# A change to a kernel

A Trainium2 kernel in raw Bass for eight cores. Each change is traced through the code before it is run; then its result is given, and at the end why.

## The inputs

From the reference program:

~~~python
kernel_name = 'mk_prb_d1_jaxref_1024_5067e7'
def setup_inputs(seed: int = 0):
    np.random.seed(seed)
    _w = jnp.asarray
    def _L0_attn_setup():
        import jax, jax.numpy as jnp
        import numpy as np
        B, S, D = (4, 2048, 1024)
        H, K = (16, 64)
        EPS = 0.001
        key = jax.random.key(seed)
        ks = jax.random.split(key, 11)
        s = 0.02
        return {'x': jax.random.normal(ks[0], (B, S, D), jnp.float32), 'Wq': jax.random.normal(ks[1], (D, H, K), jnp.float32) * s, 'bq': jnp.zeros((H, K), jnp.float32), 'Wk': jax.random.normal(ks[2], (D, H, K), jnp.float32) * s, 'bk': jnp.zeros((H, K), jnp.float32), 'Wv': jax.random.normal(ks[3], (D, H, K), jnp.float32) * s, 'bv': jnp.zeros((H, K), jnp.float32), 'Wo': jax.random.normal(ks[4], (H, K, D), jnp.float32) * s, 'bo': jnp.zeros((D,), jnp.float32), 'gamma': jnp.ones((D,), jnp.float32), 'beta': jnp.zeros((D,), jnp.float32)}
    _L0_attn_in = _L0_attn_setup()
    def _L0_ffn_setup():
        import jax, jax.numpy as jnp
        import numpy as np
        FF_DIM = 2048
        TOP_K = 2
        key = jax.random.key(seed)
        k1, k2, k3, k4 = jax.random.split(key, 4)
        B, S, D, E, F = (2, 2048, 1024, 8, FF_DIM)
        std = 0.006
        return {'x': jax.random.normal(k1, (B, S, D), dtype=jnp.float32), 'gate_w': jax.random.normal(k2, (D, E), dtype=jnp.float32) * 0.02, 'gate_up_w': jax.random.normal(k3, (E, D, 2 * F), dtype=jnp.float32) * std, 'down_w': jax.random.normal(k4, (E, F, D), dtype=jnp.float32) * std}
    _L0_ffn_in = _L0_ffn_setup()
    _d = {
        "L0_attn_x": _L0_attn_in["x"],
        "L0_attn_Wq": _L0_attn_in["Wq"],
        "L0_attn_bq": _L0_attn_in["bq"],
        "L0_attn_Wk": _L0_attn_in["Wk"],
        "L0_attn_bk": _L0_attn_in["bk"],
        "L0_attn_Wv": _L0_attn_in["Wv"],
        "L0_attn_bv": _L0_attn_in["bv"],
        "L0_attn_Wo": _L0_attn_in["Wo"],
        "L0_attn_bo": _L0_attn_in["bo"],
        "L0_attn_gamma": _L0_attn_in["gamma"],
        "L0_attn_beta": _L0_attn_in["beta"],
        "L0_ffn_gate_w": _L0_ffn_in["gate_w"],
        "L0_ffn_gate_up_w": _L0_ffn_in["gate_up_w"],
        "L0_ffn_down_w": _L0_ffn_in["down_w"],
    }
    _x0 = _d["L0_attn_x"]
    _d["L0_attn_x"] = jax.random.normal(jax.random.fold_in(jax.random.key(seed), 1), (2, 8192, 1024), dtype=_x0.dtype)
    del _x0
    return _d
~~~

## The kernel

This version passes the check below. Parts that the changes do not touch are left out, as marked.

~~~python
import numpy as np
from contextlib import ExitStack
import concourse.bass as bass
import concourse.mybir as mybir
from concourse.bass_utils import run_bass_kernel_spmd
F32 = mybir.dt.float32
BF16 = mybir.dt.bfloat16
I32 = mybir.dt.int32
U8 = mybir.dt.uint8
AF = mybir.ActivationFunctionType
ALU = mybir.AluOpType
AX = mybir.AxisListType
D = 1024
DC = 8
EXPERTS = 8
FF = 2048
FC = 16
EXP_BIAS = -20.0
S = 8192
Q = 2048
NT = S // 128
TQ = Q // 128
NCH = S // 512
OCH = Q // 512
NP = 8
NQB = Q // 512
KC = S // 128
STEPS = NQB * KC
NSTEP = NP * STEPS
BT = 256
NBK = (2 * Q + EXPERTS * (BT - 1)) // BT
NJ = Q // BT
NPIECE = 12
NRING = 12
PAST_END = 65536.0
NPC = 12 * EXPERTS
RC_J, RC_B, RC_P = 0, EXPERTS * NJ, EXPERTS * NJ + NBK * EXPERTS
RC_I = RC_P + NPIECE
RC_N = RC_I + EXPERTS
N_RO = 41
def expert_steps():
    st = []
    for b in range(NBK):
        st.append(("gu", b, 0))
        if b:
            st.append(("dn", b - 1, 0))
        st += [("gu", b, u) for u in range(1, 8)]
    return st + [("dn", NBK - 1, 0)]
def weight_pieces():
    out = []
    for kind, b, u in expert_steps():
        out += [(b, u)] if kind == "gu" else [(b, 8 + j) for j in range(4)]
    return out
# ... lines 54 to 62 left out
    at, done = [], 0
# ... lines 64 to 68 left out
SIDE = side_work()
def gen_a(m, q):
    p, c = m // NCH, m % NCH
    if p == 0:
        return c
    return NCH + (NCH + OCH) * (p - 1) + (2 * c + q if c < OCH else OCH + c)
def chunk_loads(m):
    first = NCH + (m - NCH) % 3
    return (m - first) // 3 + 1
def build_program():
    nc = bass.Bass("TRN2", target_bir_lowering=False)
    d_x = nc.dram_tensor("x", [S, D], F32, kind="ExternalInput").ap()
    d_wq = nc.dram_tensor("wq", [NP, 128, D], F32, kind="ExternalInput").ap()
    d_wk = nc.dram_tensor("wk", [NP, 128, D], F32, kind="ExternalInput").ap()
    d_wv = nc.dram_tensor("wv", [NP, 128, D], F32, kind="ExternalInput").ap()
    d_wo = nc.dram_tensor("wo", [128, DC * D], F32, kind="ExternalInput").ap()
    d_bqr = nc.dram_tensor("bq_r", [128, NP], F32, kind="ExternalInput").ap()
    d_bkr = nc.dram_tensor("bk_r", [128, NP], F32, kind="ExternalInput").ap()
    d_bvr = nc.dram_tensor("bv_r", [NP, 128, 128], F32, kind="ExternalInput").ap()
    d_bo = nc.dram_tensor("bo", [1, D], F32, kind="ExternalInput").ap()
    d_gw = nc.dram_tensor("gatew_r", [128, DC * EXPERTS], F32, kind="ExternalInput").ap()
    d_gam = nc.dram_tensor("gamma_rep", [128, D], F32, kind="ExternalInput").ap()
    d_bet = nc.dram_tensor("beta_rep", [128, D], F32, kind="ExternalInput").ap()
    d_gup = nc.dram_tensor("gate_up", [EXPERTS, 128, 32, DC * 128], F32, kind="ExternalInput").ap()
    d_dwn = nc.dram_tensor("down", [EXPERTS, 128, FC * D], F32, kind="ExternalInput").ap()
    d_tri = nc.dram_tensor("tri", [128, 256], F32, kind="ExternalInput").ap()
    d_rc = nc.dram_tensor("rconst", [128, RC_N], F32, kind="ExternalInput").ap()
    d_idn = nc.dram_tensor("ident", [128, 128], F32, kind="ExternalInput").ap()
    d_one = nc.dram_tensor("ones", [1, 128], F32, kind="ExternalInput").ap()
    d_xnT = nc.dram_tensor("xnT", [NCH, 128, DC * 512], BF16, kind="Internal").ap()
    d_wsc = nc.dram_tensor("wsc", [EXPERTS * 128 * NPIECE, 4 * D], BF16, kind="Internal").ap()
    d_xno = nc.dram_tensor("xno", [Q, D], BF16, kind="Internal").ap()
    d_xs = nc.dram_tensor("xs", [NBK * BT, D], BF16, kind="Internal").ap()
    d_y = nc.dram_tensor("y", [NBK * BT, D], F32, kind="Internal").ap()
    d_out = nc.dram_tensor("out", [Q, D], F32, kind="ExternalOutput").ap()
    with ExitStack() as ctx:
        en = ctx.enter_context
        def sb(name, n, dt, parts=128):
            return en(nc.sbuf_tensor(name, [parts, n], dt))
# ... lines 108 to 123 left out
        rden = sb("rden", 8, F32)
        idxa = sb("idxa", TQ, I32)
        idxb = sb("idxb", TQ, I32)
        wta = sb("wta", TQ, F32)
        wtb = sb("wtb", TQ, F32)
        widx = sb("widx", NBK * NPIECE, I32)
        arena = en(nc.sbuf_tensor("arena", [128, 196928], U8))
        abase = nc.lookup_mls(arena).memorylocations[0].addr
        def at(name, n, dt, off):
            return nc.alloc_sbuf_tensor_at(name, [128, n], dt, offset=abase + off)
# ... lines 134 to 156 left out
        prod = at("prod", TQ * EXPERTS, F32, ro + 6144)
# ... lines 158 to 167 left out
        cmpb = at("cmpb", NBK * EXPERTS, F32, ro + 7424)
        tri = at("tri_s", 256, BF16, ro + 8192)
        rcon = at("rcon", RC_N, F32, ro + 8704)
        zero = at("zero", D, BF16, ro + 10240)
        xown = at("xown", 2 * D, BF16, ro + 12288)
        wob = at("wob", DC * D, BF16, 180544)
        yf = at("yf", 2 * D, F32, 0)
# ... lines 175 to 181 left out
        silb = at("silb", 2 * 512, F32, 65856)
        yst = at("yst", 2 * D, F32, 69952)
        ring = at("ring", NRING * 4 * D, BF16, 82240)
        base = at("base", 2 * D, F32, 0)
        yga = at("yga", 2 * D, F32, 8192)
        ygb = at("ygb", 2 * D, F32, 16384)
        psA = en(nc.psum_tensor("psA", [128, 2048], F32))
        psB = en(nc.psum_tensor("psB", [128, 1024], F32))
        psK = en(nc.psum_tensor("psK", [128, 512], F32))
        psV = en(nc.psum_tensor("psV", [128, 512], F32))
        def sem(name):
            return en(nc.semaphore(name))
# ... lines 194 to 205 left out
        d_ow = [sem("d_ow%d" % i) for i in range(2)]
        d_xb = [sem("d_xb%d" % i) for i in range(3)]
        d_w = [sem("d_w%d" % i) for i in range(NRING)]
        d_yw = [sem("d_yw%d" % i) for i in range(2)]
        d_ga = [sem("d_ga%d" % i) for i in range(2)]
        d_gb = [sem("d_gb%d" % i) for i in range(2)]
        d_ba = [sem("d_ba%d" % i) for i in range(2)]
        d_fo = [sem("d_fo%d" % i) for i in range(2)]
        t_tr = sem("t_tr")
        t_k = sem("t_k")
        t_v = sem("t_v")
# ... lines 217 to 236 left out
        a_y = sem("a_y")
# ... lines 238 to 247 left out
        v_ro = sem("v_ro")
# ... lines 249 to 255 left out
        v_out = sem("v_out")
        v_hid = sem("v_hid")
        v_y0 = sem("v_y0")
        v_c1 = sem("v_c1")
        v_cmb = sem("v_cmb")
        acc = [psB[:, 0:512], psB[:, 512:1024], psK[:], psV[:]]
        def xslot(n):
            return xst[:, (n % 12) * D:(n % 12 + 1) * D]
        def xn_tile(n):
            return ctxb[:, n * D:(n + 1) * D] if n < TQ else xnb[:, (n % 3) * D:(n % 3 + 1) * D]
        def chunk(m):
            return xnT[:, (m % 3) * DC * 512:(m % 3 + 1) * DC * 512]
        def chunk3(m):
            return chunk(m).rearrange("p (c n) -> p c n", c=DC)
        def weights(p, which):
            o = ((p % 2) * 3 + which) * D
            return wqkv[:, o:o + D]
        def v_chunk(p, c):
            return vx[p % 2][:].rearrange("p (k h o) -> p k h o", k=KC, h=2)[:, 4 * c:4 * c + 4, :, 0:64]
        def wo_out(t, half):
            if t % 2 == 0:
                return psB[:, half * 512:(half + 1) * 512]
            return (psK if half == 0 else psV)[:]
        def prog_sync(E):
            def load_tile(n):
                if n >= 12:
                    E.wait_ge(a_nm, n - 11)
                E.dma_start(out=xslot(n), in_=d_x[n * 128:(n + 1) * 128, :]).then_inc(d_xl[n % 12], 16)
            def store_chunk(c):
                E.wait_ge(a_ev, 4 * c + 4)
                E.dma_start(out=d_xnT[c], in_=chunk(c)).then_inc(d_st[c % 3], 16)
# ... lines 287 to 292 left out
            for m in range(NCH, NP * NCH):
# ... lines 294 to 296 left out
                if m - 3 < NCH:
                    E.wait_ge(d_st[m % 3], 16 * ((m - 3) // 3 + 1))
                    if m - 3 < OCH:
                        E.wait_ge(t_q, m - 2)
                E.wait_ge(t_k, gen_a(m - 3, 1 if (m - 3) % NCH < OCH and m - 3 >= NCH else 0) + 1)
                E.wait_ge(t_v, m - 2)
                E.dma_start(out=chunk(m), in_=d_xnT[c]).then_inc(d_xt[m % 3], 16)
# ... lines 304 to 314 left out
            def load_block(b):
                E.dma_start_transpose(
                    out=xtb[:, (b % 3) * DC * BT:(b % 3 + 1) * DC * BT].rearrange("p (c n) -> p c n", c=DC),
                    in_=d_xs[b * BT:(b + 1) * BT, :]).then_inc(d_xb[b % 3], 16)
            def store_block(b):
                E.wait_ge(v_y0, b + 1)
                E.dma_start(out=d_y[b * BT:b * BT + 128, :], in_=yst[:, 0:D]).then_inc(d_yw[0], 16)
                E.wait_ge(a_y, b + 1)
                E.dma_start(out=d_y[b * BT + 128:(b + 1) * BT, :], in_=yst[:, D:2 * D]).then_inc(d_yw[1], 16)
            for b in range(NBK):
                if b >= 3:
                    E.wait_ge(t_gu, 8 * (b - 2))
                load_block(b)
                if b >= 2:
                    store_block(b - 2)
            store_block(NBK - 2)
            for i in range(2):
                E.wait_ge(d_ow[i], 16 * TQ // 2)
            for t in range(2):
                E.dma_start(out=base[:, t * D:(t + 1) * D], in_=d_out[t * 128:(t + 1) * 128, :]).then_inc(d_ba[t], 16)
            store_block(NBK - 1)
            for t in range(2, TQ):
                E.wait_ge(d_fo[t % 2], 16 * (t // 2))
                E.dma_start(out=base[:, (t % 2) * D:(t % 2 + 1) * D],
                            in_=d_out[t * 128:(t + 1) * 128, :]).then_inc(d_ba[t % 2], 16)
            for i in range(2):
                E.wait_ge(d_yw[i], 16 * NBK)
                E.wait_ge(d_ga[i], 16 * TQ // 2)
                E.wait_ge(d_gb[i], 16 * TQ // 2)
                E.wait_ge(d_ba[i], 16 * TQ // 2)
                E.wait_ge(d_fo[i], 16 * TQ // 2)
        def prog_gpsimd(E):
            def load_weights(p):
                for i, src in enumerate((d_wq, d_wk, d_wv)):
                    E.dma_start(out=weights(p, i), in_=src[p]).then_inc(d_w0[p % 2], 16)
                E.dma_start(out=bvr[:, (p % 2) * 128:(p % 2 + 1) * 128], in_=d_bvr[p]).then_inc(d_w0[p % 2], 16)
# ... lines 351 to 357 left out
            E.dma_start(out=tri[:], in_=d_tri).then_inc(d_pre, 16)
            E.dma_start(out=rcon[:], in_=d_rc).then_inc(d_pre, 16)
            load_weights(1)
            E.wait_ge(a_nm, TQ)
# ... lines 362 to 365 left out
            E.dma_start(out=d_xs.rearrange("(p n) d -> p n d", p=128),
                        in_=zero[:].unsqueeze(1).to_broadcast([128, NBK * BT // 128, D])).then_inc(d_z, 16)
            E.wait_ge(v_ro, N_RO)
            E.wait_ge(d_xn, 16)
            E.wait_ge(d_z, 16)
            for t in range(TQ):
# ... lines 372 to 376 left out
                for idx in (idxa, idxb):
                    E.indirect_dma_start(
                        out=d_xs, out_offset=bass.IndirectOffsetOnAxis(ap=idx[:, t:t + 1], axis=0),
                        in_=xo, in_offset=None).then_inc(d_sx[t % 2], 16)
            k = 0
            for p in range(NP - 1):
                if p + 2 < NP:
                    E.wait_ge(t_k, gen_a(NCH * p + NCH - 1, 0) + 1)
# ... lines 385 to 406 left out
            def load_piece(i):
                b, pc = pieces[i]
                if i >= NRING:
                    ob, op = pieces[i - NRING]
                    if op < 8:
                        E.wait_ge(t_gu, 8 * ob + op + 1)
                    else:
                        E.wait_ge(t_dp, 4 * ob + op - 8 + 1)
                sl = i % NRING
                E.indirect_dma_start(
                    out=ring[:, sl * 4 * D:(sl + 1) * 4 * D], out_offset=None, in_=d_wsc,
                    in_offset=bass.IndirectOffsetOnAxis(ap=widx[:, b * NPIECE + pc:b * NPIECE + pc + 1], axis=0),
                    bounds_check=last_row, oob_is_err=False).then_inc(d_w[sl], 16)
            for i in range(4):
                E.wait_ge(d_pc[i], 16 * NPC // 4)
# ... lines 422 to 430 left out
            def add_beta(t):
                E.wait_ge(d_o[t % 2], 16 * (t // 2 + 1))
                if t >= 2:
                    E.wait_ge(d_ow[t % 2], 16 * (t // 2))
                E.tensor_tensor(out=outst[:, (t % 2) * D:(t % 2 + 1) * D], in0=xre[:, (t % 2) * D:(t % 2 + 1) * D],
                                in1=betr[:], op=ALU.add).then_inc(g_xb, 1)
            add_beta(0)
            add_beta(1)
            for t in range(TQ):
                E.wait_ge(v_out, t + 1)
                E.dma_start(out=d_out[t * 128:(t + 1) * 128, :],
                            in_=outst[:, (t % 2) * D:(t % 2 + 1) * D]).then_inc(d_ow[t % 2], 16)
                if t + 2 < TQ:
                    add_beta(t + 2)
            for i in range(NRING, len(pieces)):
                load_piece(i)
            for i in range(2):
                E.wait_ge(d_yw[i], 16 * NBK)
            for t in range(TQ):
                if t >= 2:
                    E.wait_ge(v_cmb, t - 1)
                for idx, dst, landed in ((idxa, yga, d_ga), (idxb, ygb, d_gb)):
                    E.indirect_dma_start(
                        out=dst[:, (t % 2) * D:(t % 2 + 1) * D], out_offset=None, in_=d_y,
                        in_offset=bass.IndirectOffsetOnAxis(ap=idx[:, t:t + 1], axis=0)).then_inc(landed[t % 2], 16)
        def prog_tensor(E):
            def transpose_tile(n):
                E.wait_ge(a_nm, n + 1)
                if n >= 2:
                    E.wait_ge(a_ev, n - 1)
                o = (n % 2) * 1024
                for c in range(DC):
                    mm = E.matmul(psA[:, o + c * 128:o + (c + 1) * 128], xn_tile(n)[:, c * 128:(c + 1) * 128], idn[:],
                                  start=(c % 4 == 0), stop=(c % 4 == 3))
                mm.then_inc(t_tr, 1)
            def k_part(p, m, c):
                return E.matmul(psK[:], weights(p, 1)[:, c * 128:(c + 1) * 128], chunk3(m)[:, c, :],
                                start=(c == 0), stop=(c == DC - 1))
            def q_part(p, m, c, ps):
                return E.matmul(ps, weights(p, 0)[:, c * 128:(c + 1) * 128], chunk3(m)[:, c, :],
                                start=(c == 0), stop=(c == DC - 1))
            def v_part(p, m, j, c):
                return E.matmul(psV[:, j * 128:(j + 1) * 128], chunk3(m)[:, c, j * 128:(j + 1) * 128],
                                weights(p, 2)[:, c * 128:(c + 1) * 128],
                                start=(j == 0 and c == 0), stop=(j == 3 and c == DC - 1))
            def first_k(m):
                E.wait_ge(a_ev, 4 * m + 4)
                if m:
                    E.wait_ge(v_k, m)
                for c in range(DC):
                    mm = k_part(0, m, c)
                mm.then_inc(t_k, 1)
            def first_v(m):
                if m:
                    E.wait_ge(v_v, m)
                for j in range(4):
                    for c in range(DC):
                        mm = v_part(0, m, j, c)
                mm.then_inc(t_v, 1)
# ... lines 490 to 606 left out
            def project_out(t):
                E.wait_ge(a_ct, t + 1)
                if t >= 2:
                    E.wait_ge(v_y, t - 1)
                for half in range(2):
                    for c in range(DC):
                        E.matmul(wo_out(t, half), ctxt[:, (t % 2) * D + c * 128:(t % 2) * D + (c + 1) * 128],
                                 wob[:, c * D + half * 512:c * D + half * 512 + 512], start=(c == 0), stop=False)
                    mm = E.matmul(wo_out(t, half), onesb[:], bob[0:1, half * 512:half * 512 + 512],
                                  start=False, stop=True)
                mm.then_inc(t_wo, 1)
# ... lines 618 to 663 left out
        def prog_scalar(E):
            def chunk_rstd(c):
                E.wait_ge(v_ag, 4 * c + 4)
                var = mv[:].rearrange("p (n o) -> p n o", o=2)[:, 4 * c:4 * c + 4, 1]
                E.activation(lnt[:, 4 * c:4 * c + 4], var, AF.Ln, bias=constv[:, 0:1]).then_inc(a_ln, 1)
                E.wait_ge(a_ln, c + 1)
                E.activation(rstd[:, 4 * c:4 * c + 4], lnt[:, 4 * c:4 * c + 4], AF.Exp, scale=-0.5).then_inc(a_rs, 1)
            def normalise(n):
                if n % 4 == 0:
                    E.wait_ge(v_nr, n // 4 + 1)
                if n - 3 >= TQ:
                    E.wait_ge(t_tr, n - 2)
                E.activation(xn_tile(n), xslot(n), AF.Identity, bias=nmr[:, n:n + 1],
                             scale=rstd[:, n:n + 1]).then_inc(a_nm, 1)
            def evacuate_tile(n):
                m = n // 4
                E.wait_ge(t_tr, n + 1)
                if n % 4 == 0 and m >= 3:
                    E.wait_ge(d_st[m % 3], 16 * (m // 3))
                    E.wait_ge(t_k, m - 2)
                    E.wait_ge(t_v, m - 2)
                    E.wait_ge(t_lg, min(m - 2, OCH))
                E.activation(chunk3(m)[:, :, (n % 4) * 128:(n % 4 + 1) * 128],
                             psA[:, (n % 2) * 1024:(n % 2 + 1) * 1024].rearrange("p (c n) -> p c n", c=DC),
                             AF.Copy).then_inc(a_ev, 1)
# ... lines 689 to 700 left out
            for g in range(NSTEP):
                E.wait_ge(t_s, g + 1)
                E.activation(pt[:, (g % 4) * 1024:(g % 4 + 1) * 1024], psA[:, (g % 2) * 1024:(g % 2 + 1) * 1024],
                             AF.Exp, bias=EXP_BIAS, scale=0.125).then_inc(a_exp, 1)
            def evacuate_ctx(t):
                E.wait_ge(t_ct, t + 1)
                if t >= 2:
                    E.wait_ge(t_wo, t - 1)
                else:
                    E.wait_ge(t_pv, NSTEP)
                E.activation(ctxt[:, (t % 2) * D:(t % 2 + 1) * D], psA[:, (t % 2) * 1024:(t % 2 + 1) * 1024],
                             AF.Copy).then_inc(a_ct, 1)
            def normalise_own(t):
                E.wait_ge(d_o[t % 2], 16 * (t // 2 + 1))
                if t >= 2:
                    E.wait_ge(v_out, t - 1)
                E.activation(yf[:, (t % 2) * D:(t % 2 + 1) * D], xre[:, (t % 2) * D:(t % 2 + 1) * D], AF.Identity,
                             bias=nmr[:, t:t + 1], scale=rstd[:, t:t + 1]).then_inc(a_xf, 1)
            def second_rstd(t):
                i = t % 2
                E.wait_ge(v_ag2, t + 1)
                E.activation(lnt2[:, i:i + 1], mv2[:, 2 * i + 1:2 * i + 2], AF.Ln,
                             bias=constv[:, 1:2]).then_inc(a_ln2, 1)
                E.wait_ge(a_ln2, t + 1)
                E.activation(rstd2[:, i:i + 1], lnt2[:, i:i + 1], AF.Exp, scale=-0.5).then_inc(a_rs2, 1)
            evacuate_ctx(0)
            normalise_own(0)
# ... lines 728 to 735 left out
            for kind, b, u in expert_steps():
# ... lines 737 to 742 left out
                                 psA[:, (n % 2) * 1024:(n % 2) * 1024 + 512], AF.Silu).then_inc(a_sil, 1)
                else:
                    E.wait_ge(t_dp, 4 * (b + 1))
                    if b:
                        E.wait_ge(d_yw[1], 16 * b)
                    E.activation(yst[:, D:D + 512], acc[2], AF.Copy)
                    E.activation(yst[:, D + 512:2 * D], acc[3], AF.Copy).then_inc(a_y, 1)
            for t in range(TQ):
                E.wait_ge(v_cmb, t + 1)
                E.dma_start(out=d_out[t * 128:(t + 1) * 128, :],
                            in_=base[:, (t % 2) * D:(t % 2 + 1) * D]).then_inc(d_fo[t % 2], 16)
        def prog_vector(E):
            def tile_stats(n):
                E.wait_ge(d_xl[n % 12], 16 * (n // 12 + 1))
                so = (n % 2) * 12
                E.bn_stats(stats[:, so:so + 6], xslot(n)[:, 0:512])
                E.bn_stats(stats[:, so + 6:so + 12], xslot(n)[:, 512:1024]).then_inc(v_bn, 1)
            def tile_moments(n):
                so = (n % 2) * 12
                E.wait_ge(v_bn, n + 1)
                E.bn_aggr(mv[:, 2 * n:2 * n + 2], stats[:, so:so + 12]).then_inc(v_ag, 1)
            def evacuate_k(m):
                p, c = m // NCH, m % NCH
                E.wait_ge(t_k, gen_a(m, 0) + 1)
                E.tensor_scalar(out=kt[p % 2][:, c * 512:(c + 1) * 512], in0=psK[:], scalar1=bkr[:, p:p + 1],
                                scalar2=None, op0=ALU.add).then_inc(v_k, 1)
            def evacuate_q(m):
                p, c = m // NCH, m % NCH
                E.wait_ge(t_k, gen_a(m, 1) + 1)
                E.tensor_scalar(out=qt_[p % 2][:, c * 512:(c + 1) * 512], in0=psK[:], scalar1=bqr[:, p:p + 1],
                                scalar2=None, op0=ALU.add).then_inc(v_k, 1)
            def evacuate_first_q(c):
                E.wait_ge(t_q, c + 1)
                E.tensor_scalar(out=qt_[0][:, c * 512:(c + 1) * 512], in0=psB[:, 512:1024], scalar1=bqr[:, 0:1],
                                scalar2=None, op0=ALU.add).then_inc(v_q, 1)
            def evacuate_v(m):
                p, c = m // NCH, m % NCH
                E.wait_ge(t_v, m + 1)
                E.tensor_tensor(out=v_chunk(p, c), in0=psV[:].rearrange("p (j h o) -> p j h o", j=4, h=2),
                                in1=bvr[:, (p % 2) * 128:(p % 2 + 1) * 128].rearrange("p (h o) -> p h o", h=2)
                                .unsqueeze(1).to_broadcast([128, 4, 2, 64]), op=ALU.add).then_inc(v_v, 1)
            def by_token(t):
                return t[:].rearrange("p (t e) -> p t e", e=EXPERTS)
            def per_token(t):
                return t[:].unsqueeze(2).to_broadcast([128, TQ, EXPERTS])
            def route_logits():
                E.wait_ge(t_lg, OCH)
                lg = psB[:, 0:128].rearrange("p (t e) -> p t e", e=EXPERTS)
                E.tensor_reduce(pmax[:], lg, AX.X, ALU.max).then_inc(v_ro, 1)
                E.wait_ge(v_ro, 1)
                E.tensor_tensor(out=by_token(lgm), in0=lg, in1=per_token(pmax), op=ALU.subtract).then_inc(v_lg, 1)
            def route_choose():
                n = 1
                numbers = rcon[:, RC_I:RC_N].unsqueeze(1).to_broadcast([128, TQ, EXPERTS])
                E.wait_ge(a_rx, 1)
                for k in range(2):
                    src = el if k == 0 else rest
                    chosen = mask if k == 0 else sel
                    E.tensor_reduce(pmax[:], by_token(src), AX.X, ALU.max).then_inc(v_ro, 1)
                    n += 1
                    E.wait_ge(v_ro, n)
                    E.tensor_tensor(out=by_token(prod), in0=by_token(src), in1=per_token(pmax),
                                    op=ALU.is_equal).then_inc(v_ro, 1)
                    n += 1
                    E.wait_ge(v_ro, n)
                    E.scalar_tensor_tensor(out=by_token(prod), in0=by_token(prod), scalar=-100.0, in1=numbers,
                                           op0=ALU.mult, op1=ALU.add).then_inc(v_ro, 1)
                    n += 1
                    E.wait_ge(v_ro, n)
                    E.tensor_reduce(psm[:], by_token(prod), AX.X, ALU.min).then_inc(v_ro, 1)
                    n += 1
                    E.wait_ge(v_ro, n)
                    E.tensor_tensor(out=by_token(chosen), in0=by_token(prod), in1=per_token(psm),
                                    op=ALU.is_equal).then_inc(v_ro, 1)
                    n += 1
                    E.wait_ge(v_ro, n)
                    if k == 0:
                        E.scalar_tensor_tensor(out=rest[:], in0=mask[:], scalar=-4.0, in1=el[:],
                                               op0=ALU.mult, op1=ALU.add).then_inc(v_ro, 1)
                        n += 1
                        E.wait_ge(v_ro, n)
                E.tensor_add(mask[:], mask[:], sel[:]).then_inc(v_ro, 1)
                n += 1
                E.wait_ge(v_ro, n)
                E.tensor_copy(maskb[:], mask[:]).then_inc(v_mk, 1)
                E.tensor_mul(routw[:], mask[:], el[:]).then_inc(v_ro, 1)
                n += 1
                E.wait_ge(v_ro, n)
                E.tensor_reduce(psm[:], by_token(routw), AX.X, ALU.add).then_inc(v_ro, 1)
                n += 1
                E.wait_ge(v_ro, n)
                E.reciprocal(psm[:], psm[:]).then_inc(v_ro, 1)
                n += 1
                E.wait_ge(v_ro, n)
                E.tensor_tensor(out=by_token(routw), in0=by_token(routw), in1=per_token(psm),
                                op=ALU.mult).then_inc(v_ro, 1)
                n += 1
                return n
            def route_slots(n):
# ... lines 842 to 887 left out
                E.tensor_tensor(out=by_token(posm), in0=by_token(rank),
                                in1=boff[:].unsqueeze(1).to_broadcast([128, TQ, EXPERTS]),
                                op=ALU.add).then_inc(v_ro, 1)
                n += 1
                E.wait_ge(v_ro, n)
# ... lines 893 to 897 left out
                E.scalar_tensor_tensor(out=ebs[:, 1:NBK], in0=same[:, 1:NBK], scalar=PAST_END, in1=eb[:, 1:NBK],
                                       op0=ALU.mult, op1=ALU.add).then_inc(v_ro, 1)
                n += 1
                E.wait_ge(v_ro, n)
                E.tensor_tensor(out=widx[:].rearrange("p (b s) -> p b s", s=NPIECE),
                                in0=ebs[:].unsqueeze(2).to_broadcast([128, NBK, NPIECE]),
                                in1=rcon[:, RC_P:RC_I].unsqueeze(1).to_broadcast([128, NBK, NPIECE]),
                                op=ALU.add).then_inc(v_ro, 1)
                n += 1
                E.wait_ge(v_ro, n)
# ... lines 908 to 911 left out
                E.tensor_reduce(pmax[:], by_token(posm), AX.X, ALU.max)
                E.tensor_reduce(psm[:], by_token(posm), AX.X, ALU.add).then_inc(v_ro, 1)
                n += 1
                E.wait_ge(v_ro, n)
# ... lines 916 to 921 left out
                E.tensor_scalar(out=idxb[:], in0=psm[:], scalar1=-1.0, scalar2=None, op0=ALU.add)
                E.tensor_mul(prod[:], prod[:], routw[:]).then_inc(v_ro, 1)
                n += 1
                E.wait_ge(v_ro, n)
                E.tensor_reduce(wta[:], by_token(prod), AX.X, ALU.add).then_inc(v_ro, 1)
                n += 1
                E.wait_ge(v_ro, n)
                E.tensor_sub(prod[:], routw[:], prod[:]).then_inc(v_ro, 1)
                n += 1
                E.wait_ge(v_ro, n)
                E.tensor_reduce(wtb[:], by_token(prod), AX.X, ALU.add).then_inc(v_ro, 1)
                assert n + 1 == N_RO
            E.memset(constv[:, 0:1], 1e-5)
            E.memset(constv[:, 1:2], 1e-3).then_inc(v_cst, 1)
            E.memset(zero[:], 0.0).then_inc(v_cst, 1)
            E.memset(vx[0][:].rearrange("p (k o) -> p k o", o=65)[:, :, 64:65], 1.0)
            E.wait_ge(d_pre, 128)
            n_ro = 0
            for c in range(NCH + 3):
# ... lines 941 to 955 left out
                if c < NCH:
                    E.wait_ge(a_rs, c + 1)
                    mean = mv[:].rearrange("p (n o) -> p n o", o=2)[:, 4 * c:4 * c + 4, 0]
                    E.scalar_tensor_tensor(out=nmr[:, 4 * c:4 * c + 4], in0=mean, scalar=-1.0,
                                           in1=rstd[:, 4 * c:4 * c + 4], op0=ALU.mult, op1=ALU.mult).then_inc(v_nr, 1)
                if c == 6:
                    route_logits()
                elif c == 8:
                    n_ro = route_choose()
# ... lines 965 to 968 left out
            def finish_block(n):
                p, qb = n // NQB, n % NQB
                co = (n % 2) * 520
                E.wait_ge(t_pv, KC * (n + 1))
                E.tensor_copy(cx[:, co:co + 260], psB[:, 0:260])
                E.tensor_copy(cx[:, co + 260:co + 520], psB[:, 512:772]).then_inc(v_cx, 1)
                E.wait_ge(v_cx, n + 1)
                cx3 = cx[:, co:co + 520].rearrange("p (i o) -> p i o", o=65)
                E.reciprocal(rden[:], cx3[:, :, 64]).then_inc(v_rd, 1)
                E.wait_ge(v_rd, n + 1)
                if n == 0:
                    E.wait_ge(d_xn, 16)
                for hh in range(2):
                    dst = ctxb[:].rearrange("p (t n) -> p t n", t=TQ)[:, 4 * qb:4 * qb + 4,
                                                                      p * 128 + hh * 64:p * 128 + hh * 64 + 64]
                    op = E.tensor_tensor(out=dst, in0=cx3[:, 4 * hh:4 * hh + 4, 0:64],
                                         in1=rden[:, 4 * hh:4 * hh + 4].unsqueeze(2).to_broadcast([128, 4, 64]),
                                         op=ALU.mult)
                op.then_inc(v_ct, 1)
# ... lines 988 to 997 left out
                        elif kind == "v" and i == (3, 1):
                            evacuate_v(m)
            finish_block(NP * NQB - 1)
            E.wait_ge(d_wo_, 48)
            for t in range(TQ):
                i = t % 2
                y = yf[:, i * D:(i + 1) * D]
# ... lines 1005 to 1017 left out
                E.scalar_tensor_tensor(out=y, in0=y, scalar=mv2[:, 2 * i:2 * i + 1], in1=gamr[:],
                                       op0=ALU.subtract, op1=ALU.mult).then_inc(v_gm, 1)
                E.wait_ge(v_gm, t + 1)
                E.wait_ge(a_rs2, t + 1)
                E.wait_ge(g_xb, t + 1)
                E.scalar_tensor_tensor(out=o, in0=y, scalar=rstd2[:, i:i + 1], in1=o,
                                       op0=ALU.mult, op1=ALU.add).then_inc(v_out, 1)
            for kind, b, u in expert_steps():
                if kind == "gu":
# ... lines 1027 to 1030 left out
                                 psA[:, (n % 2) * 1024 + 512:(n % 2) * 1024 + 1024]).then_inc(v_hid, 1)
                else:
                    E.wait_ge(t_dp, 4 * (b + 1))
                    if b:
                        E.wait_ge(d_yw[0], 16 * b)
                    E.tensor_copy(yst[:, 0:512], acc[0])
                    E.tensor_copy(yst[:, 512:D], acc[1]).then_inc(v_y0, 1)
            for t in range(TQ):
                sl = slice((t % 2) * D, (t % 2 + 1) * D)
                E.wait_ge(d_ba[t % 2], 16 * (t // 2 + 1))
                E.wait_ge(d_ga[t % 2], 16 * (t // 2 + 1))
                E.scalar_tensor_tensor(out=base[:, sl], in0=yga[:, sl], scalar=wta[:, t:t + 1], in1=base[:, sl],
                                       op0=ALU.mult, op1=ALU.add).then_inc(v_c1, 1)
                E.wait_ge(d_gb[t % 2], 16 * (t // 2 + 1))
                E.wait_ge(v_c1, t + 1)
                E.scalar_tensor_tensor(out=base[:, sl], in0=ygb[:, sl], scalar=wtb[:, t:t + 1], in1=base[:, sl],
                                       op0=ALU.mult, op1=ALU.add).then_inc(v_cmb, 1)
        with nc.Block() as block:
            block.sync(prog_sync)
            block.tensor(prog_tensor)
# ... lines 1051 to 1054 left out
def make_in_maps(n_cores, L0_attn_x, Wq, bq, Wk, bk, Wv, bv, Wo, bo,
                 gamma, beta, gate_w, gate_up_w, down_w):
    f32 = np.float32
    X = np.asarray(L0_attn_x, f32)
    def rows(w):
        return np.ascontiguousarray(np.asarray(w, f32).reshape(DC, 128, D).transpose(1, 0, 2).reshape(128, DC * D))
    def by_pair(w):
        return np.ascontiguousarray(np.asarray(w, f32).reshape(DC, 128, NP, 128)
                                    .transpose(2, 1, 0, 3).reshape(NP, 128, D))
# ... lines 1064 to 1083 left out
    rconst = np.zeros((128, RC_N), f32)
    rconst[:, RC_J:RC_B] = np.tile(np.arange(NJ) * BT, EXPERTS)
    rconst[:, RC_B:RC_P] = np.repeat(np.arange(NBK), EXPERTS)
    rconst[:, RC_P:RC_I] = np.arange(128)[:, None] * NPIECE + np.arange(NPIECE)[None, :]
    rconst[:, RC_I:] = np.arange(EXPERTS)
    n_q = X.shape[1] // Q
    in_maps = []
    for c in range(n_cores):
# ... lines 1092 to 1115 left out
~~~

## The check

Each version is built for the chip and then run in the instruction-level simulator with its race detector on. The run must end, and the outputs must be finite and agree with the reference within bounds. A version can fail by a data race, a semaphore race, a deadlock, NaN or inf, wrong values, a read of memory that it has not written, or a refusal by the build. The simulator fills memory that was never written with NaN and refuses most reads of bytes that still belong to an earlier tile.

## Change 1, to the kernel above

~~~diff
--- before.py
+++ after.py
@@ -33,10 +33,12 @@
 NPIECE = 12
 NRING = 12
 PAST_END = 65536.0
+PAST_ROW = 65536
 NPC = 12 * EXPERTS
 RC_J, RC_B, RC_P = 0, EXPERTS * NJ, EXPERTS * NJ + NBK * EXPERTS
 RC_I = RC_P + NPIECE
-RC_N = RC_I + EXPERTS
+RC_T = RC_I + EXPERTS
+RC_N = RC_T + TQ
 N_RO = 41
 def expert_steps():
     st = []
@@ -99,7 +101,7 @@
     d_wsc = nc.dram_tensor("wsc", [EXPERTS * 128 * NPIECE, 4 * D], BF16, kind="Internal").ap()
     d_xno = nc.dram_tensor("xno", [Q, D], BF16, kind="Internal").ap()
     d_xs = nc.dram_tensor("xs", [NBK * BT, D], BF16, kind="Internal").ap()
-    d_y = nc.dram_tensor("y", [NBK * BT, D], F32, kind="Internal").ap()
+    d_slot = nc.dram_tensor("slot", [NBK * BT, 2], I32, kind="Internal").ap()
     d_out = nc.dram_tensor("out", [Q, D], F32, kind="ExternalOutput").ap()
     with ExitStack() as ctx:
         en = ctx.enter_context
@@ -124,9 +126,8 @@
         rden = sb("rden", 8, F32)
         idxa = sb("idxa", TQ, I32)
         idxb = sb("idxb", TQ, I32)
-        wta = sb("wta", TQ, F32)
-        wtb = sb("wtb", TQ, F32)
         widx = sb("widx", NBK * NPIECE, I32)
+        slots = sb("slots", 4 * NBK, I32)
         arena = en(nc.sbuf_tensor("arena", [128, 196928], U8))
         abase = nc.lookup_mls(arena).memorylocations[0].addr
         def at(name, n, dt, off):
@@ -168,6 +169,8 @@
         cmpb = at("cmpb", NBK * EXPERTS, F32, ro + 7424)
         tri = at("tri_s", 256, BF16, ro + 8192)
         rcon = at("rcon", RC_N, F32, ro + 8704)
+        chosen = at("chosen", 4 * TQ, I32, 172608)[:].rearrange("p (k t o) -> p k t o", k=2, t=TQ)
+        chosen_w = at("chosen_w", 4 * TQ, F32, 172608)[:].rearrange("p (k t o) -> p k t o", k=2, t=TQ)
         zero = at("zero", D, BF16, ro + 10240)
         xown = at("xown", 2 * D, BF16, ro + 12288)
         wob = at("wob", DC * D, BF16, 180544)
@@ -182,9 +185,10 @@
         silb = at("silb", 2 * 512, F32, 65856)
         yst = at("yst", 2 * D, F32, 69952)
         ring = at("ring", NRING * 4 * D, BF16, 82240)
-        base = at("base", 2 * D, F32, 0)
-        yga = at("yga", 2 * D, F32, 8192)
-        ygb = at("ygb", 2 * D, F32, 16384)
+        sbase = nc.lookup_mls(slots).memorylocations[0].addr
+        slot_row = slots[:].rearrange("p (b o) -> p b o", o=2)
+        slot_w = nc.alloc_sbuf_tensor_at("slot_w", [128, 4 * NBK], F32, offset=sbase)[:].rearrange(
+            "p (b o) -> p b o", o=2)
         psA = en(nc.psum_tensor("psA", [128, 2048], F32))
         psB = en(nc.psum_tensor("psB", [128, 1024], F32))
         psK = en(nc.psum_tensor("psK", [128, 512], F32))
@@ -207,10 +211,9 @@
         d_xb = [sem("d_xb%d" % i) for i in range(3)]
         d_w = [sem("d_w%d" % i) for i in range(NRING)]
         d_yw = [sem("d_yw%d" % i) for i in range(2)]
-        d_ga = [sem("d_ga%d" % i) for i in range(2)]
-        d_gb = [sem("d_gb%d" % i) for i in range(2)]
-        d_ba = [sem("d_ba%d" % i) for i in range(2)]
-        d_fo = [sem("d_fo%d" % i) for i in range(2)]
+        d_si = sem("d_si")
+        d_sw = sem("d_sw")
+        d_sl = sem("d_sl")
         t_tr = sem("t_tr")
         t_k = sem("t_k")
         t_v = sem("t_v")
@@ -256,8 +259,7 @@
         v_out = sem("v_out")
         v_hid = sem("v_hid")
         v_y0 = sem("v_y0")
-        v_c1 = sem("v_c1")
-        v_cmb = sem("v_cmb")
+        v_tk = sem("v_tk")
         acc = [psB[:, 0:512], psB[:, 512:1024], psK[:], psV[:]]
         def xslot(n):
             return xst[:, (n % 12) * D:(n % 12 + 1) * D]
@@ -316,33 +318,12 @@
                 E.dma_start_transpose(
                     out=xtb[:, (b % 3) * DC * BT:(b % 3 + 1) * DC * BT].rearrange("p (c n) -> p c n", c=DC),
                     in_=d_xs[b * BT:(b + 1) * BT, :]).then_inc(d_xb[b % 3], 16)
-            def store_block(b):
-                E.wait_ge(v_y0, b + 1)
-                E.dma_start(out=d_y[b * BT:b * BT + 128, :], in_=yst[:, 0:D]).then_inc(d_yw[0], 16)
-                E.wait_ge(a_y, b + 1)
-                E.dma_start(out=d_y[b * BT + 128:(b + 1) * BT, :], in_=yst[:, D:2 * D]).then_inc(d_yw[1], 16)
             for b in range(NBK):
                 if b >= 3:
                     E.wait_ge(t_gu, 8 * (b - 2))
                 load_block(b)
-                if b >= 2:
-                    store_block(b - 2)
-            store_block(NBK - 2)
-            for i in range(2):
-                E.wait_ge(d_ow[i], 16 * TQ // 2)
-            for t in range(2):
-                E.dma_start(out=base[:, t * D:(t + 1) * D], in_=d_out[t * 128:(t + 1) * 128, :]).then_inc(d_ba[t], 16)
-            store_block(NBK - 1)
-            for t in range(2, TQ):
-                E.wait_ge(d_fo[t % 2], 16 * (t // 2))
-                E.dma_start(out=base[:, (t % 2) * D:(t % 2 + 1) * D],
-                            in_=d_out[t * 128:(t + 1) * 128, :]).then_inc(d_ba[t % 2], 16)
             for i in range(2):
                 E.wait_ge(d_yw[i], 16 * NBK)
-                E.wait_ge(d_ga[i], 16 * TQ // 2)
-                E.wait_ge(d_gb[i], 16 * TQ // 2)
-                E.wait_ge(d_ba[i], 16 * TQ // 2)
-                E.wait_ge(d_fo[i], 16 * TQ // 2)
         def prog_gpsimd(E):
             def load_weights(p):
                 for i, src in enumerate((d_wq, d_wk, d_wv)):
@@ -378,6 +359,16 @@
                     E.indirect_dma_start(
                         out=d_xs, out_offset=bass.IndirectOffsetOnAxis(ap=idx[:, t:t + 1], axis=0),
                         in_=xo, in_offset=None).then_inc(d_sx[t % 2], 16)
+            E.wait_ge(v_tk, 3)
+            E.dma_start(out=d_slot.rearrange("(p n) o -> p (n o)", p=128), in_=slots[:]).then_inc(d_si, 16)
+            E.wait_ge(d_si, 16)
+            for t in range(TQ):
+                for k, idx in enumerate((idxa, idxb)):
+                    E.indirect_dma_start(
+                        out=d_slot, out_offset=bass.IndirectOffsetOnAxis(ap=idx[:, t:t + 1], axis=0),
+                        in_=chosen[:, k, t, :], in_offset=None).then_inc(d_sw, 16)
+            E.wait_ge(d_sw, 16 * 2 * TQ)
+            E.dma_start(out=slot_row, in_=d_slot.rearrange("(b p) o -> p b o", p=128)).then_inc(d_sl, 16)
             k = 0
             for p in range(NP - 1):
                 if p + 2 < NP:
@@ -442,17 +433,28 @@
                             in_=outst[:, (t % 2) * D:(t % 2 + 1) * D]).then_inc(d_ow[t % 2], 16)
                 if t + 2 < TQ:
                     add_beta(t + 2)
+            last_token = E.to_reg(Q - 1)
+            def add_block(b):
+                E.wait_ge(v_y0, b + 1)
+                E.wait_ge(a_y, b + 1)
+                for i in range(2):
+                    if b:
+                        E.wait_ge(d_yw[i], 16 * b)
+                for i in range(2):
+                    E.indirect_dma_start(
+                        out=d_out, out_offset=bass.IndirectOffsetOnAxis(ap=slot_row[:, 2 * b + i, 0:1], axis=0),
+                        in_=yst[:, i * D:(i + 1) * D], in_offset=None, compute_op=ALU.add,
+                        bounds_check=last_token, oob_is_err=False).then_inc(d_yw[i], 16)
+            E.wait_ge(d_sl, 16)
+            for i in range(2):
+                E.wait_ge(d_ow[i], 16 * TQ // 2)
             for i in range(NRING, len(pieces)):
+                b, pc = pieces[i]
+                if pc == 4 and b >= 2:
+                    add_block(b - 2)
                 load_piece(i)
-            for i in range(2):
-                E.wait_ge(d_yw[i], 16 * NBK)
-            for t in range(TQ):
-                if t >= 2:
-                    E.wait_ge(v_cmb, t - 1)
-                for idx, dst, landed in ((idxa, yga, d_ga), (idxb, ygb, d_gb)):
-                    E.indirect_dma_start(
-                        out=dst[:, (t % 2) * D:(t % 2 + 1) * D], out_offset=None, in_=d_y,
-                        in_offset=bass.IndirectOffsetOnAxis(ap=idx[:, t:t + 1], axis=0)).then_inc(landed[t % 2], 16)
+            add_block(NBK - 2)
+            add_block(NBK - 1)
         def prog_tensor(E):
             def transpose_tile(n):
                 E.wait_ge(a_nm, n + 1)
@@ -743,14 +745,12 @@
                                  psA[:, (n % 2) * 1024:(n % 2) * 1024 + 512], AF.Silu).then_inc(a_sil, 1)
                 else:
                     E.wait_ge(t_dp, 4 * (b + 1))
+                    E.wait_ge(d_sl, 16)
                     if b:
                         E.wait_ge(d_yw[1], 16 * b)
-                    E.activation(yst[:, D:D + 512], acc[2], AF.Copy)
-                    E.activation(yst[:, D + 512:2 * D], acc[3], AF.Copy).then_inc(a_y, 1)
-            for t in range(TQ):
-                E.wait_ge(v_cmb, t + 1)
-                E.dma_start(out=d_out[t * 128:(t + 1) * 128, :],
-                            in_=base[:, (t % 2) * D:(t % 2 + 1) * D]).then_inc(d_fo[t % 2], 16)
+                    w = slot_w[:, 2 * b + 1, 1:2]
+                    E.activation(yst[:, D:D + 512], acc[2], AF.Copy, scale=w)
+                    E.activation(yst[:, D + 512:2 * D], acc[3], AF.Copy, scale=w).then_inc(a_y, 1)
         def prog_vector(E):
             def tile_stats(n):
                 E.wait_ge(d_xl[n % 12], 16 * (n // 12 + 1))
@@ -791,9 +791,12 @@
                 E.tensor_reduce(pmax[:], lg, AX.X, ALU.max).then_inc(v_ro, 1)
                 E.wait_ge(v_ro, 1)
                 E.tensor_tensor(out=by_token(lgm), in0=lg, in1=per_token(pmax), op=ALU.subtract).then_inc(v_lg, 1)
+            def token_rows():
+                for k in range(2):
+                    E.tensor_copy(chosen[:, k, :, 0], rcon[:, RC_T:RC_N]).then_inc(v_tk, 1)
             def route_choose():
                 n = 1
-                numbers = rcon[:, RC_I:RC_N].unsqueeze(1).to_broadcast([128, TQ, EXPERTS])
+                numbers = rcon[:, RC_I:RC_T].unsqueeze(1).to_broadcast([128, TQ, EXPERTS])
                 E.wait_ge(a_rx, 1)
                 for k in range(2):
                     src = el if k == 0 else rest
@@ -923,17 +926,19 @@
                 E.tensor_mul(prod[:], prod[:], routw[:]).then_inc(v_ro, 1)
                 n += 1
                 E.wait_ge(v_ro, n)
-                E.tensor_reduce(wta[:], by_token(prod), AX.X, ALU.add).then_inc(v_ro, 1)
+                E.tensor_reduce(chosen_w[:, 0, :, 1], by_token(prod), AX.X, ALU.add).then_inc(v_ro, 1)
                 n += 1
                 E.wait_ge(v_ro, n)
                 E.tensor_sub(prod[:], routw[:], prod[:]).then_inc(v_ro, 1)
                 n += 1
                 E.wait_ge(v_ro, n)
-                E.tensor_reduce(wtb[:], by_token(prod), AX.X, ALU.add).then_inc(v_ro, 1)
+                E.tensor_reduce(chosen_w[:, 1, :, 1], by_token(prod), AX.X, ALU.add).then_inc(v_ro, 1)
                 assert n + 1 == N_RO
             E.memset(constv[:, 0:1], 1e-5)
             E.memset(constv[:, 1:2], 1e-3).then_inc(v_cst, 1)
             E.memset(zero[:], 0.0).then_inc(v_cst, 1)
+            E.memset(slot_w[:, :, 1:2], 0.0)
+            E.memset(slot_row[:, :, 0:1], PAST_ROW).then_inc(v_tk, 1)
             E.memset(vx[0][:].rearrange("p (k o) -> p k o", o=65)[:, :, 64:65], 1.0)
             E.wait_ge(d_pre, 128)
             n_ro = 0
@@ -958,7 +963,9 @@
                     mean = mv[:].rearrange("p (n o) -> p n o", o=2)[:, 4 * c:4 * c + 4, 0]
                     E.scalar_tensor_tensor(out=nmr[:, 4 * c:4 * c + 4], in0=mean, scalar=-1.0,
                                            in1=rstd[:, 4 * c:4 * c + 4], op0=ALU.mult, op1=ALU.mult).then_inc(v_nr, 1)
-                if c == 6:
+                if c == 5:
+                    token_rows()
+                elif c == 6:
                     route_logits()
                 elif c == 8:
                     n_ro = route_choose()
@@ -1031,20 +1038,13 @@
                                  psA[:, (n % 2) * 1024 + 512:(n % 2) * 1024 + 1024]).then_inc(v_hid, 1)
                 else:
                     E.wait_ge(t_dp, 4 * (b + 1))
+                    E.wait_ge(d_sl, 16)
                     if b:
                         E.wait_ge(d_yw[0], 16 * b)
-                    E.tensor_copy(yst[:, 0:512], acc[0])
-                    E.tensor_copy(yst[:, 512:D], acc[1]).then_inc(v_y0, 1)
-            for t in range(TQ):
-                sl = slice((t % 2) * D, (t % 2 + 1) * D)
-                E.wait_ge(d_ba[t % 2], 16 * (t // 2 + 1))
-                E.wait_ge(d_ga[t % 2], 16 * (t // 2 + 1))
-                E.scalar_tensor_tensor(out=base[:, sl], in0=yga[:, sl], scalar=wta[:, t:t + 1], in1=base[:, sl],
-                                       op0=ALU.mult, op1=ALU.add).then_inc(v_c1, 1)
-                E.wait_ge(d_gb[t % 2], 16 * (t // 2 + 1))
-                E.wait_ge(v_c1, t + 1)
-                E.scalar_tensor_tensor(out=base[:, sl], in0=ygb[:, sl], scalar=wtb[:, t:t + 1], in1=base[:, sl],
-                                       op0=ALU.mult, op1=ALU.add).then_inc(v_cmb, 1)
+                    w = slot_w[:, 2 * b, 1:2]
+                    E.tensor_scalar(out=yst[:, 0:512], in0=acc[0], scalar1=w, scalar2=None, op0=ALU.mult)
+                    E.tensor_scalar(out=yst[:, 512:D], in0=acc[1], scalar1=w, scalar2=None,
+                                    op0=ALU.mult).then_inc(v_y0, 1)
         with nc.Block() as block:
             block.sync(prog_sync)
             block.tensor(prog_tensor)
@@ -1085,7 +1085,8 @@
     rconst[:, RC_J:RC_B] = np.tile(np.arange(NJ) * BT, EXPERTS)
     rconst[:, RC_B:RC_P] = np.repeat(np.arange(NBK), EXPERTS)
     rconst[:, RC_P:RC_I] = np.arange(128)[:, None] * NPIECE + np.arange(NPIECE)[None, :]
-    rconst[:, RC_I:] = np.arange(EXPERTS)
+    rconst[:, RC_I:RC_T] = np.arange(EXPERTS)
+    rconst[:, RC_T:] = np.arange(128)[:, None] + 128 * np.arange(TQ)[None, :]
     n_q = X.shape[1] // Q
     in_maps = []
     for c in range(n_cores):
~~~

### Trace

1. The diff in order:
   - Constants: PAST_ROW, RC_T and a longer RC_N.
   - DRAM: `d_y` goes and `d_slot` [5888, 2] I32 comes.
   - SBUF: `wta`, `wtb` go; `slots` [128, 92] I32 comes. `chosen`/`chosen_w` share arena byte 172608; `base`, `yga`, `ygb` go; `slot_w` aliases `slots`.
   - Semaphores: d_ga, d_gb, d_ba, d_fo, v_c1, v_cmb go; d_si, d_sw, d_sl, v_tk come.
   - Sync: `store_block` and base loads go.
   - GpSimd: a slot-table build, then `add_block` in place of the final gathers.
   - Scalar and vector: the down-projection evacuation is scaled by `w`; the final combine goes.
   - Vector: `token_rows` at c == 5, two memsets, weights reduced into `chosen_w`.
   - Host: token numbers in `rconst`.

2. Sizes. NBK = (4096 + 2040) // 256 = 23, so there are 5888 slots and 46 half blocks. `slots` holds 4 * 23 = 92 words, which is 46 pairs; "(p n) o -> p (n o)" gives 46 rows per partition, also 92 words. RC_I = 64 + 184 + 12 = 260, RC_T = 268, RC_N = 284. `rcon` takes 1136 bytes from ro + 8704, ending at ro + 9840, below `zero` at ro + 10240. The `numbers` slice now ends at RC_T and stays 8 wide. Fixed SBUF grows by 368 - 128 = 240 bytes; the total cannot be formed from the printed lines.

3. Who writes `chosen`? `token_rows` copies `rcon[:, RC_T:RC_N]`, [128, 16], into word 0 for k = 0 and 1, converting fp32 to int32. The values p + 128 t reach 2047, exact. `rcon` landed before `E.wait_ge(d_pre, 128)`. The reduces write word 1 as fp32 under increments 40 and 41 of `v_ro`. The local `chosen` in `route_choose` shadows only inside that function; `token_rows` sees the outer one.
   GpSimd passes `E.wait_ge(v_ro, N_RO)` and `E.wait_ge(v_tk, 3)` before scattering. Three increments exist: the memset and two copies. The `slot_w` memset has none, but it precedes the counted memset on the vector queue, which the Trainium skill's PSUM page calls strict FIFO. Both memsets write disjoint words and are followed by many vector instructions before the routing ends. No word is unwritten.

4. Is byte 172608 free at that time? The range is 172608 to 172864. `ring` covers 82240 to 180544, so it includes it. Ring loads follow `E.wait_ge(d_sw, 16 * 2 * TQ)` in GpSimd program order, after all 32 scatters have read their sources. The other arena tenants of the first phase are in left-out lines, so whether an earlier tenant is live there is not decided on the page.

5. Slot table order. `d_slot` receives padding (65536, 0.0); `d_si` 16 is awaited. Then 32 scatters, each [128, 2] words, add 16 to `d_sw`; the only wait is for 512, all of them, so no partial count is used. Every assignment has its own slot, so the scattered rows are disjoint. The reload "(b p) o -> p b o" follows that wait, and the earlier read of `slots` ended with `d_si`. The reload and `slot_row` are both [128, 46, 2]. Scalar and vector wait `d_sl` 16 before reading `w`; GpSimd does so before `add_block`.

6. Does a slot meet the right token? Reload partition p of entry 2b + i holds slot 256b + 128i + p. The removed stores sent `yst[:, 0:D]` to rows 256b on and `yst[:, D:2 * D]` to rows 256b + 128 on, which is the same mapping. Padding carries weight 0.0 and row 65536, above `last_token` = 2047, so the bounds check drops it with `oob_is_err=False`, the same form `load_piece` uses. A real entry adds weight times y to its own token's row, as the combine did with `wta` and `wtb`.

7. Operands. `tensor_scalar` takes one PSUM tensor and a [128, 1] fp32 SBUF scalar. `activation` with `AF.Copy` takes `scale=w`: is a pointer legal for Copy? The Trainium skill's activation-table page says bias and scale may be per-partition SBUF pointers whichever table is read. Accumulating DMA belongs on GpSimd, per its DMA page, and `add_block` is there.

8. Could accumulates lose a sum? That DMA page warns of repeated indices in one DMA and of overlapping accumulates in flight. One half block belongs to one expert, and a token chooses an expert once, so valid rows do not repeat; the two halves of a block hold different tokens too. Across blocks a token can recur, for its second expert. `add_block(b)` waits for both `d_yw` at 16b before issuing either half: b = 0 waits for none, b = 1 for 16, b = 22 for 352. Each previous accumulate has therefore landed. The base rows are final because `d_ow` is 128 on both semaphores, eight stores each.

9. Does `yst` get overwritten early? Block b's vector half waits `d_yw[0]` at 16b and the scalar half `d_yw[1]` at 16b, the completion of add b - 1. `add_block` waits both `v_y0` and `a_y` at b + 1. Each wait names a full count with no later DMA on that semaphore in flight.

10. Can the GpSimd queue block itself? Pieces run (0,0..7) at 0 to 7, (1,0) at 8, (0,8..11) at 9 to 12, (1,1..7) at 13 to 19, (2,0) at 20, (1,8..11) at 21 to 24, (2,1..7) at 25 to 31. `add_block(0)` comes before piece 28. It needs down-projection 0, whose pieces end at 12: loaded. Piece 27 reuses the slot of piece 15, (1,3), needing `t_gu` 12, with no evacuation after block 0 involved.
    Middle: `add_block(1)` precedes piece 40, and piece 39 needs (2,3) done, which follows evacuation 1, which needs add 0, already issued.
    Last: the loop issues up to add 20 before (22,4); evacuation 21 needs add 20. Add 21 follows the last load and frees evacuation 22, which frees add 22. No cycle appears.

11. Removed blocks. Sync loses its stores but keeps `load_block` with `t_gu`; its closing waits ask `d_yw` for 368, exactly 23 increments each. The deleted semaphores have no printed waiter left. The early waits on `d_si` and `d_sw` depend only on DMAs already issued.

12. Weighing: order, counts, mapping and operands hold. The riskiest access is the accumulate into `d_out`, closed by `E.wait_ge(d_yw[i], 16 * b)` over both halves and the `d_ow` waits. What remains open is the unseen tenancy of byte 172608, where a race would be the likeliest fault. The forecast is a pass.

Verdict before the run: it passes the check (chance of passing: 75 in 100).

### Result

The version read memory that it had not written, or went out of bounds.

~~~text
RuntimeError: Attempt to read data for sbuf tensor slots (id: 26) accessed memory that's potentially conflicting with
  - slot_w_98 (line 190, 
~~~

## Trying a fix

The message, cut after its first entry, refuses a read through `slots` (id 26) because its bytes potentially conflict with `slot_w_98`, the alias placed at line 190. The vector memset writes 0.0 through `slot_w` into word 1 of each pair; after `v_tk` 3, GpSimd reads all 92 words through the I32 `slots` for `d_slot`. Ordering is right, but the bytes belong to another tensor. The added `alloc_sbuf_tensor_at("slot_w", ...)` set it off. `chosen_w` and `chosen` at 172608 repeat the slip: the reduces write one, the scatters read the other. The repair needs one tensor per pair. F32 holds weights and the exact numbers 0 to 2047 and 65536; int32 offsets then need a conversion after the reload, done per block into a small separate tensor before `v_y0`.

~~~diff
--- before.py
+++ after.py
@@ -34,5 +34,5 @@
 NRING = 12
 PAST_END = 65536.0
-PAST_ROW = 65536
+PAST_ROW = 65536.0
 NPC = 12 * EXPERTS
 RC_J, RC_B, RC_P = 0, EXPERTS * NJ, EXPERTS * NJ + NBK * EXPERTS
@@ -102,5 +102,5 @@
     d_xno = nc.dram_tensor("xno", [Q, D], BF16, kind="Internal").ap()
     d_xs = nc.dram_tensor("xs", [NBK * BT, D], BF16, kind="Internal").ap()
-    d_slot = nc.dram_tensor("slot", [NBK * BT, 2], I32, kind="Internal").ap()
+    d_slot = nc.dram_tensor("slot", [NBK * BT, 2], F32, kind="Internal").ap()
     d_out = nc.dram_tensor("out", [Q, D], F32, kind="ExternalOutput").ap()
     with ExitStack() as ctx:
@@ -128,5 +128,6 @@
         idxb = sb("idxb", TQ, I32)
         widx = sb("widx", NBK * NPIECE, I32)
-        slots = sb("slots", 4 * NBK, I32)
+        slots = sb("slots", 4 * NBK, F32)
+        rowi = sb("rowi", 4, I32)
         arena = en(nc.sbuf_tensor("arena", [128, 196928], U8))
         abase = nc.lookup_mls(arena).memorylocations[0].addr
@@ -170,6 +171,6 @@
         tri = at("tri_s", 256, BF16, ro + 8192)
         rcon = at("rcon", RC_N, F32, ro + 8704)
-        chosen = at("chosen", 4 * TQ, I32, 172608)[:].rearrange("p (k t o) -> p k t o", k=2, t=TQ)
-        chosen_w = at("chosen_w", 4 * TQ, F32, 172608)[:].rearrange("p (k t o) -> p k t o", k=2, t=TQ)
+        chosen = at("chosen", 4 * TQ, F32, 172608)[:].rearrange("p (k t o) -> p k t o", k=2, t=TQ)
+        chosen_w = chosen
         zero = at("zero", D, BF16, ro + 10240)
         xown = at("xown", 2 * D, BF16, ro + 12288)
@@ -186,8 +187,6 @@
         yst = at("yst", 2 * D, F32, 69952)
         ring = at("ring", NRING * 4 * D, BF16, 82240)
-        sbase = nc.lookup_mls(slots).memorylocations[0].addr
         slot_row = slots[:].rearrange("p (b o) -> p b o", o=2)
-        slot_w = nc.alloc_sbuf_tensor_at("slot_w", [128, 4 * NBK], F32, offset=sbase)[:].rearrange(
-            "p (b o) -> p b o", o=2)
+        slot_w = slot_row
         psA = en(nc.psum_tensor("psA", [128, 2048], F32))
         psB = en(nc.psum_tensor("psB", [128, 1024], F32))
@@ -442,6 +441,7 @@
                         E.wait_ge(d_yw[i], 16 * b)
                 for i in range(2):
+                    c = 2 * (b % 2) + i
                     E.indirect_dma_start(
-                        out=d_out, out_offset=bass.IndirectOffsetOnAxis(ap=slot_row[:, 2 * b + i, 0:1], axis=0),
+                        out=d_out, out_offset=bass.IndirectOffsetOnAxis(ap=rowi[:, c:c + 1], axis=0),
                         in_=yst[:, i * D:(i + 1) * D], in_offset=None, compute_op=ALU.add,
                         bounds_check=last_token, oob_is_err=False).then_inc(d_yw[i], 16)
@@ -1042,4 +1042,6 @@
                     if b:
                         E.wait_ge(d_yw[0], 16 * b)
+                    c = 2 * (b % 2)
+                    E.tensor_copy(rowi[:, c:c + 2], slot_row[:, 2 * b:2 * b + 2, 0])
                     w = slot_w[:, 2 * b, 1:2]
                     E.tensor_scalar(out=yst[:, 0:512], in0=acc[0], scalar1=w, scalar2=None, op0=ALU.mult)
~~~

Each byte of both pair tables is now written and read through one tensor, so the refusal should go. `rowi` adds 16 bytes per partition. Its copy precedes the increment of `v_y0` on the same queue, and rewriting a pair for block b follows `d_yw[0]` 16b, whose add was issued after both halves of add b - 2 landed. Remaining risks are the unseen tenancy of 172608, the space total and the accumulating scatters, none of which the stopped run reached fully. Chance of passing: 70 in 100.

The patched version passed the check.

The patched version passed the simulator; it was not run on a chip. The patch removes what the check refused: both pair tables keep one owner. It does the same work as before on words that were already written and ordered, so it quiets the check and mends no fault that a chip would meet. It gives up using the reloaded words directly as offsets, adding a vector copy per block. The two table hunks are not proven separately. The forecast's "none of which the stopped run reached fully" is false of the space total: the failing version had been built, leaving only 16 bytes new.

## Why change 1 failed

The deciding rule is the check's own: it refuses most reads of bytes that still belong to another tile, this one among them, however well the accesses are ordered. Before the change, weights stood in `wta` and `wtb` (F32) and row numbers in `idxa` and `idxb` (I32), each read under the name that wrote it. On a chip the bytes were written and ordered by `v_tk`; from the code, only the checker objects to this read.

The trace in hindsight. Step 3 stopped too early: "Both memsets write disjoint words" and "No word is unwritten" are true, but the step only counted written bytes and never asked under which tensor name each was written, although step 1 had noted that `slot_w` aliases `slots`. It passed `chosen`/`chosen_w` in the same way. Step 3 also misnumbered the two weight reduces: the last is increment 41 of `v_ro` by `assert n + 1 == N_RO`, the `tensor_sub` between them is 40, so the first is 39, not 40; the wait for 41 makes the slip harmless.

Step 5 repeated the gap: after the reload under `slots`, the scaling reads `w` from `slot_w`. Steps 4 and 12 looked for the danger in the unseen tenancy of byte 172608, while both aliased pairs were visible in the diff; the patched version keeps `chosen` at that byte and passed. Step 12's riskiest access, the accumulate into `d_out`, keeps its `d_yw` waits in the patched version, so ordering there was not the cause.

To carry over. Where a change lays two named tensors over the same SBUF bytes, whatever their dtypes, check for each read that every byte was last written under the name being read; written and ordered bytes are not enough for this simulator.
